# A change to a kernel

A Trainium2 kernel in raw Bass. Each change is traced through the code before it is run; then its result is given, and at the end why.

## The kernel

This version passes the check below. Parts that the changes do not touch are left out, as marked.

~~~python
from contextlib import ExitStack
import concourse.bass as bass
import numpy as np
from concourse import mybir
P = 128
B, CH, H, W = 16, 512, 24, 12
S = H * W
T = B * S
KC = CH // P
HID, INNER, NS, RANK = 192, 384, 16, 48
HH = HID // 2
JC = INNER // P
L = 9
NT = B * L
TT = NT // 2
IB = B // 2
ROWT = S // 3
NROW = T // ROWT
XG = 8
GR = 6
NG = NROW // GR
XR = 3 * GR
TILES = T // P
E0, I0 = 4, 512
E1, I1 = 8, 256
CN = 288
NC = T // E0 // CN
EJ = TILES // E0
PIECE = 1024
PE0 = KC * (2 * I0 + CH) // PIECE
PE1 = (KC * 2 * I1 + 2 * CH) // PIECE
NP0, NP1 = E0 * PE0, E1 * PE1
MT = 2 * TILES + E1
ZT = 4
XSR = 4
GRING = 4
TB = (6, 7, 0)
RB = (6, 0)
RC = 256
def metaformer(nc, x, c_mat, c_ind, c_up, c_rout, pe_W, vec_hid, in_W, vec_inner, a_log, xproj, dt_W, out_W,
               w_ffn, router, out):
    f32, f32r, i32 = mybir.dt.float32, mybir.dt.float32r, mybir.dt.int32
    ALU, ACT, AX = mybir.AluOpType, mybir.ActivationFunctionType, mybir.AxisListType
    ds = bass.ds
    bc_dram = nc.dram_tensor("bc_dram", (2, 2 * NS, NT), f32, kind="Internal").ap()
    stat_dram = nc.dram_tensor("stat_dram", (2, E0, EJ * P), f32, kind="Internal").ap()
    xs_dram = nc.dram_tensor("xs_dram", (MT * P, CH), f32, kind="Internal").ap()
    y_dram = nc.dram_tensor("y_dram", (MT * P, CH), f32, kind="Internal").ap()
    ctx = ExitStack()
    with ctx:
        def sb(name, shape, dt=f32, life=ctx):
            return life.enter_context(nc.sbuf_tensor("sb_" + name, shape, dt))
        def sem(name):
            return ctx.enter_context(nc.semaphore(name))
        X = sb("X", [P, KC, T])
        mats = sb("mats", [P, 3, P])
        ident, ones, triu = mats[:, 0, :], mats[:, 1, :], mats[:, 2, :]
        eps = sb("eps", [P, 2])
        zero = sb("zero", [P, P])
        raw = sb("raw", [P, 2, PIECE])
        MV = sb("MV", [P, NROW, 2])
        ST6 = sb("ST6", [P, 2, GR, 6])
        SD = sb("SD", [P, NROW])
        RS = sb("RS", [P, NROW])
        PS = ctx.enter_context(nc.psum_tensor("ps", [P, 8, 512], f32))
        mix = ExitStack()
        before = nc.sbuf_bytes_remaining
        score = sb("score", [P, 2, TILES], f32, mix)
        pos = sb("pos", [P, 2, TILES], i32, mix)
        tile_expert = sb("tile_expert", [P, MT], i32, mix)
        tile_end = sb("tile_end", [P, E1], i32, mix)
        kept = before - nc.sbuf_bytes_remaining
        tables = ExitStack()
        R = {n: sb("R_" + n, [P, TILES, E1], f32, tables)
# ... lines 75 to 83 left out
        MR = sb("MR", [P, 2 * TILES], f32, mix)
# ... lines 85 to 116 left out
        ind = sb("ind", [ROWT, 3], f32, patch)
        RI = sb("RI", [ROWT, NROW, 3], f32, patch)
        RM = sb("RM", [ROWT, NROW, 3], f32, patch)
# ... lines 120 to 124 left out
        Bb = sb("Bb", [P, 2 * NS, NT], f32, body)
        a1 = sb("a1", [P, 2, NS, NT], f32, body)
        body.close()
        moe_in = ExitStack()
        XN = sb("XN", [P, TILES, CH], f32, moe_in)
        rout = sb("rout", [P, E1 + TILES + MT + E1 * TILES], f32, moe_in)
        e8 = {n: sb("e_" + n, [P, E1], f32, moe_in) for n in ("nt", "end", "base")}
        tcmp = sb("tcmp", [P, MT, E1 - 1], f32, moe_in)
        texp = sb("texp", [P, MT], f32, moe_in)
        nmr = sb("nmr", [P, TILES], f32, moe_in)
        eyeR = sb("eyeR", [P, KC, P + E1], f32, moe_in)
        rw = eyeR[:, :, P:]
        logits = sb("logits", [P, TILES, E1], f32, moe_in)
        moe_in_end = nc.sbuf_bytes_remaining
        moe_in.close()
        mix.close()
        ffn0 = ExitStack()
        w0 = [None, sb("w0_1", [P, 2, PE0 * PIECE], f32r, ffn0)]
        rmb = sb("rmb", [P, 2, CN], f32, ffn0)
# ... lines 144 to 152 left out
        ffn1 = ExitStack()
        sb("pad2", [P, kept // 4], f32, ffn1)
        xs = sb("xs", [P, XSR, CH], f32, ffn1)
# ... lines 156 to 161 left out
        ysb = sb("ysb", [P, 2, CH], f32, ffn1)
# ... lines 163 to 166 left out
        W1B = 2 * 2 * PE1 * PIECE * 4
        assert moe_in_end >= W1B // 2 and nc.sbuf_bytes_remaining >= W1B
        sb("pad1", [P, (nc.sbuf_bytes_remaining - W1B) // 4], f32, ffn1)
        w1 = sb("w1", [P, 2, 2, 2 * PE1, 512], f32r, ffn1)
        ffn1.close()
        Xe = X[:, :, :].rearrange("p k (t e) -> p k e t", e=E0)
        w8 = rout[:, 0:E1]
        j128 = rout[:, E1:E1 + TILES]
        iMT = rout[:, E1 + TILES:E1 + TILES + MT]
        jmask = rout[:, E1 + TILES + MT:]
        one8 = ones[:, 0:E1]
        consts, filled = sem("consts"), sem("filled")
        x_loaded = [sem(f"x_loaded_{g}") for g in range(XG)]
        mixw, upm = sem("mix_weights"), sem("up_matrix")
        tp_ready, xtok_ready = sem("tp_ready"), sem("xtok_ready")
# ... lines 182 to 194 left out
        lt_ready, lt_free, lst_done, lmv_done = sem("lt_ready"), sem("lt_free"), sem("lst_done"), sem("lmv_done")
        lsd_ready, mr_ready = sem("lsd_ready"), sem("mr_ready")
# ... lines 197 to 204 left out
        dn_ready, dn_free = sem("dn_ready"), sem("dn_free")
        wb_ready, wb_sb, rw_ready = sem("wb_ready"), sem("wb_sb"), sem("rw_ready")
        logits_ready, r_e, r_O, r_pre, r_tot = (sem("logits_ready"), sem("router_exp"), sem("router_onehot"),
                                               sem("router_prefix"), sem("router_totals"))
        routed, rexp_in, xnorm, nmr_ready = sem("routed"), sem("rexp_in"), sem("xnorm"), sem("nmr_ready")
        scattered = sem("scattered")
        w1_ready, slot_free = sem("w1_ready"), sem("slot_free")
        xs_loaded = [sem(f"xs_loaded_{r}") for r in range(XSR)]
        t_ready, xt_hi, xt_ready = sem("t_ready"), sem("xt_hi"), sem("xt_ready")
        g_up, sgt_ready, h_ready = sem("g_up"), sem("sgt_ready"), sem("h_ready")
        th_ready, ht_hi, ht_ready = sem("th_ready"), sem("ht_hi"), sem("ht_ready")
        d_ready, y_out, y_stored = sem("d_ready"), sem("y_out"), [sem("y_stored_0"), sem("y_stored_1")]
        g_loaded = [sem(f"g_loaded_{r}") for r in range(GRING)]
        gs_ready, gt_ready = sem("gs_ready"), sem("gt_ready")
        f_ready, f_added, stored = sem("f_ready"), sem("f_added"), sem("stored")
        def behind(engine, signal, i):
            if not isinstance(i, int) or i >= 2:
                engine.wait_ge(signal, i - 1)
        def router_banks(t):
            return PS[:, RB[t % 2]:RB[t % 2] + 2, :].rearrange("p b (h n) -> p (b h) n", n=RC)
# ... lines 225 to 228 left out
        def _(sp):
            sp.dma_start(mats[:, :, :], c_mat).then_inc(consts, 16)
            def load_mix_weights(l):
                for dst, src in ((ind[:, :], c_ind), (peW[:, :, :], pe_W[l]), (inW[:, :, :], in_W[l]),
                                 (vinn[:, :, :], vec_inner[l]), (alog[:, :, :], a_log[l]),
                                 (xpW[:, :, :], xproj[l]), (dtW[:, :], dt_W[l]), (outW[:, :, :], out_W[l])):
                    sp.dma_start(dst, src).then_inc(mixw, 16)
                sp.dma_start(vhid[:, :, :], vec_hid[l:l + 1].broadcast_to((TT, 3, HID))).then_inc(mixw, 16)
                sp.dma_start(upS[:, :, :], c_up).then_inc(mixw, 16)
            def exchange(l):
                sp.wait_ge(bc_ready, l + 1)
                sp.dma_start(bc_dram[l], bc[:, :]).then_inc(bc_out, 16)
                sp.wait_ge(bc_out, l * 16 + 16)
                sp.wait_ge(p_ready, l * 2 + 2)
                sp.dma_start(Bb[:, :, :], bc_dram[l:l + 1].broadcast_to((P, 2 * NS, NT))).then_inc(bc_in, 16)
            for b in range(B):
                if b == 2:
                    load_mix_weights(0)
                sp.dma_start(X[:, :, b * S:(b + 1) * S], x[b].rearrange("(k p) s -> p k s", p=P))\
                    .then_inc(x_loaded[b // (B // XG)], 16)
            sp.wait_ge(dve, 2)
            exchange(0)
            zrow = xs_dram.rearrange("(m p z) c -> m p (z c)", z=ZT, p=P)
            with sp.Fori(0, MT // ZT) as m:
                sp.dma_start(zrow[ds(m, 1)].rearrange("m p (a c) -> p (m a) c", c=P),
                             zero[:, :].unsqueeze(1).broadcast_to((P, ZT * CH // P, P))).then_inc(filled, 16)
            sp.wait_ge(statT_ready, 1)
            sp.dma_start(stat_dram.rearrange("a e (j t) -> (a e j) t", t=P), statT[:, :]).then_inc(stats_out, 16)
            sp.wait_ge(stats_out, 16)
            with sp.Fori(0, E0) as e:
                for c in range(NC):
                    sp.wait_ge(rm_free, e * NC + c + 1)
                    sp.dma_start(rmb[:, :, :],
                                 stat_dram[:, ds(e, 1), c * CN:(c + 1) * CN].rearrange("a e n -> e a n")
                                 .broadcast_to((P, 2, CN))).then_inc(rm_loaded, 16)
            sp.wait_ge(dn_free, E0 * NC + 1)
            load_mix_weights(1)
            exchange(1)
            sp.wait_ge(y_ready, 2)
            sp.dma_start(rw, router).then_inc(upm, 16)
            sp.wait_ge(up_added, 2 * B + 2 * B)
            sp.wait_ge(g_ready, 2 + 2)
            sp.dma_start(rout[:, :], c_rout).then_inc(upm, 16)
            sp.wait_ge(scattered, 16 * 2 * TILES)
            xs_t = xs_dram.rearrange("(m p) c -> m p c", p=P)
            y_t = y_dram.rearrange("(m p) c -> m p c", p=P)
            def load(i, r):
                if not isinstance(i, int):
                    sp.wait_ge(t_ready, i - (XSR - 1))
                sp.dma_start(xs[:, r:r + 1, :], xs_t[i:i + 1].rearrange("m p c -> p m c") if isinstance(i, int)
                             else xs_t[ds(i, 1)].rearrange("m p c -> p m c")).then_inc(xs_loaded[r], 16)
            def store(i, r):
                sp.wait_ge(y_out, i + 1)
                sp.dma_start(y_t[ds(i, 1)].rearrange("m p c -> p m c"), ysb[:, r:r + 1, :]).then_inc(y_stored[r], 16)
            for i in range(XSR):
                load(i, i)
            with sp.Fori(0, MT // XSR - 1) as g:
                for r in range(XSR):
                    load(g * XSR + (r + XSR), r)
                    store(g * XSR + r, r % 2)
            for r in range(XSR):
                store(MT - XSR + r, r % 2)
            for b in range(B):
                sp.wait_ge(f_added, -(-S * (b + 1) // P))
                sp.dma_start(out[b].rearrange("(k p) s -> p k s", p=P), X[:, :, b * S:(b + 1) * S])\
# ... lines 294 to 296 left out
        def _(pool):
            def split(p, dst_h, dst_l):
                r = p % 2
                pool.wait_ge(raw_loaded[r], 16 * (p // 2 + 1))
                pool.tensor_copy(dst_h, raw[:, r, :]).then_inc(split_step, 1)
                pool.wait_ge(split_step, 2 * p + 1)
                pool.tensor_tensor(dst_l, raw[:, r, :], dst_h.bitcast(f32), ALU.subtract).then_inc(split_step, 1)
                pool.wait_ge(split_step, 2 * p + 2)
                if p + 2 < NP0 + NP1:
                    pool.dma_start(raw[:, r, :], w_ffn[p + 2]).then_inc(raw_loaded[r], 16)
            def scan_inputs(l):
                pool.wait_ge(du_ready, l + 1)
                pool.wait_ge(bc_in, l * 16 + 16)
                for j in range(JC):
                    if j >= 2:
                        pool.wait_ge(scanned, l * JC + j - 1)
                    pool.tensor_tensor(db[:, j % 2, :, :], du[:, j:j + 1, :].broadcast_to((P, NS, NT)),
                                       Bb[:, 0:NS, :], ALU.mult).then_inc(db_ready, 1)
            pool.dma_start(raw[:, 0, :], w_ffn[0]).then_inc(raw_loaded[0], 16)
            pool.dma_start(raw[:, 1, :], w_ffn[1]).then_inc(raw_loaded[1], 16)
            scan_inputs(0)
            pool.wait_ge(y_ready, 1)
            for e in range(E0):
                if e == 1:
                    pool.wait_ge(stats_out, 16)
                if e >= 2:
                    pool.wait_ge(dn_ready, (e - 1) * NC)
                for q in range(PE0):
                    p = e * PE0 + q
                    split(p, *(w0[e % 2][:, a, q * PIECE:(q + 1) * PIECE] for a in range(2)))
                pool.sem_inc(w0_ready, 1)
            scan_inputs(1)
            def split_expert(e):
                for q in range(PE1):
                    split(NP0 + e * PE1 + q, *(w1[:, 1 - e % 2, a, 2 * q:2 * q + 2, :].rearrange("p k n -> p (k n)")
                                               for a in range(2)))
                pool.sem_inc(w1_ready, 1)
            pool.wait_ge(y_ready, 2)
            split_expert(0)
            pool.wait_ge(routed, 2)
            pool.wait_ge(filled, 16 * (MT // ZT))
            for t in range(TILES):
                pool.wait_ge(xnorm, t + 1)
                for k in range(2):
                    pool.indirect_dma_start(
                        xs_dram, bass.IndirectOffsetOnAxis(ap=pos[:, k, t:t + 1], axis=0), XN[:, t, :], None)\
                        .then_inc(scattered, 16)
            pool.wait_ge(scattered, 16 * 2 * TILES)
            for e in range(1, E1):
                if e >= 2:
                    end = pool.value_load(tile_end[0:1, e - 2:e - 1], min_val=1, max_val=MT)
                    pool.wait_ge(d_ready, end)
                    pool.sem_inc(slot_free, 1)
                split_expert(e)
            for r in range(2):
                pool.wait_ge(y_stored[r], 16 * (MT // 2))
            for t in range(TILES):
                if t >= GRING:
                    pool.wait_ge(gt_ready, t - GRING + 1)
                for k, g in enumerate((g1, g2)):
                    pool.indirect_dma_start(
# ... lines 358 to 360 left out
        def _(pe):
# ... lines 362 to 507 left out
            def router_tile(t):
                pe.wait_ge(up_added, 2 * B + 2 * images_before(P * (t + 1)))
                if t >= 2:
                    pe.wait_ge(logits_ready, t - 1)
                for k in range(KC):
                    at = k % 2 * RC
                    last = pe.matmul(PS[:, RB[t % 2] + k // 2, at:at + P + E1], X[:, k, t * P:(t + 1) * P],
                                     eyeR[:, k, :], start=True, stop=True)
                last.then_inc(lt_ready, 1)
# ... lines 517 to 526 left out
            O = R["O"][:, :, :].rearrange("p t e -> p (t e)")
            pe.matmul(PS[:, 2, 0:TILES * E1], triu, O, start=True, stop=True).then_inc(r_pre, 1)
            pe.matmul(PS[:, 3, 0:TILES * E1], ones, O, start=True, stop=True).then_inc(r_pre, 1)
            pe.wait_ge(routed, 2)
            def transposes(i, turn, r, s):
                pe.wait_ge(xs_loaded[r], 16 * turn + 16)
                behind(pe, xt_ready, i)
                for k in range(KC):
                    last = pe.transpose(PS[:, s, k * P:(k + 1) * P], xs[:, r, k * P:(k + 1) * P], ident)
                last.then_inc(t_ready, 1)
            def slot_of(i):
                e = pe.value_load(tile_expert[0:1, i:i + 1] if isinstance(i, int) else tile_expert[0:1, ds(i, 1)],
                                  min_val=0, max_val=E1 - 1)
                return e, (e + 1) % 2
            def gate_up(i, s, slot, ks):
                for k in ks:
                    wh = w1[:, ds(slot, 1), 0, k, :]
                    wl = w1[:, ds(slot, 1), 1, k, :]
                    pe.matmul(PS[:, 2 + s, :], xtH[:, s, k, :], wh, start=k == 0, stop=False)
                    pe.matmul(PS[:, 2 + s, :], xtL[:, s, k, :], wh, start=False, stop=False)
                    last = pe.matmul(PS[:, 2 + s, :], xtH[:, s, k, :], wl, start=False, stop=k == KC - 1)
                return last
# ... lines 549 to 554 left out
            def down(i, s, slot):
                pe.wait_ge(ht_ready, i + 1)
                behind(pe, y_out, i)
                for k in range(2):
                    wh = w1[:, ds(slot, 1), 0, KC + k, :]
                    wl = w1[:, ds(slot, 1), 1, KC + k, :]
                    pe.matmul(PS[:, 6 + s, :], htH[:, s, k, :], wh, start=k == 0, stop=False)
                    pe.matmul(PS[:, 6 + s, :], htL[:, s, k, :], wh, start=False, stop=False)
                    last = pe.matmul(PS[:, 6 + s, :], htH[:, s, k, :], wl, start=False, stop=k == 1)
                last.then_inc(d_ready, 1)
            def step(i, s, r_next, turn_next, first=False, last=False):
                if not last:
                    transposes(i + 1, turn_next, r_next, 1 - s)
                e, slot = slot_of(i)
                pe.wait_ge(w1_ready, e + 1)
                pe.wait_ge(xt_ready, i + 1)
                behind(pe, h_ready, i)
                gate_up(i, s, slot, (0, 1))
                if not first:
                    hidden_transposes(i - 1, 1 - s)
                gate_up(i, s, slot, (2, 3)).then_inc(g_up, 1)
                if not first:
                    _, before = slot_of(i - 1)
                    down(i - 1, 1 - s, before)
# ... lines 579 to 597 left out
        def _(act):
# ... lines 599 to 659 left out
            act.wait_ge(wb_ready, 1)
            act.activation(wbar[:, :], PS[:, 1, 0:E1], ACT.Copy, scale=1.0 / CH).then_inc(wb_sb, 1)
            act.wait_ge(g_ready, 2 + 2)
            for t in range(TILES):
                act.wait_ge(lt_ready, TILES + t + 1)
                act.activation(XN[:, t, :].rearrange("p (k n) -> p k n", n=P), router_banks(t)[:, :, 0:P], ACT.Copy)\
                    .then_inc(lt_free, 1)
            act.wait_ge(lmv_done, TILES + TILES)
            act.activation(SD[:, 0:TILES], MV[:, 0:TILES, 1], ACT.Sqrt, bias=eps[:, 1:2]).then_inc(lsd_ready, 1)
            act.wait_ge(rexp_in, 1)
            act.activation(R["e"][:, :, :], R["t"][:, :, :], ACT.Exp).then_inc(r_e, 1)
            act.wait_ge(r_pre, 2)
            act.activation(scT["tot"][:, :, :], PS[:, 3, 0:TILES * E1].rearrange("p (t e) -> p e t", e=E1), ACT.Copy)\
                .then_inc(r_tot, 1)
            act.wait_ge(nmr_ready, 1)
            for t in range(TILES):
                act.activation(XN[:, t, :], XN[:, t, :], ACT.Identity, scale=RS[:, t:t + 1], bias=nmr[:, t:t + 1])\
                    .then_inc(xnorm, 1)
            def x_hi(i, s):
                act.wait_ge(t_ready, i + 1)
                behind(act, g_up, i)
                act.activation(xtH[:, s, :, :], PS[:, s, :].rearrange("p (k n) -> p k n", n=P), ACT.Copy)\
                    .then_inc(xt_hi, 1)
            def silu(i, s):
                act.wait_ge(g_up, i + 1)
                behind(act, h_ready, i)
                act.activation(sgt[:, s, :], PS[:, 2 + s, 0:512:2], ACT.Silu).then_inc(sgt_ready, 1)
# ... lines 687 to 691 left out
            def y_copy(i, s, turn):
                act.wait_ge(d_ready, i + 1)
                if turn is not None:
                    act.wait_ge(y_stored[s], turn * 16)
                act.activation(ysb[:, s, :], PS[:, 6 + s, :], ACT.Copy).then_inc(y_out, 1)
            def step(i, s, turn, first=False, last=False):
                if not last:
                    x_hi(i + 1, 1 - s)
                if not first:
                    h_hi(i - 1, 1 - s)
                silu(i, s)
                if not first:
                    y_copy(i - 1, 1 - s, turn)
            act.wait_ge(scattered, 16 * 2 * TILES)
            x_hi(0, 0)
            step(0, 0, None, first=True)
            step(1, 1, None)
# ... lines 709 to 724 left out
        def _(v):
            steps = [0]
            def link(ins):
                steps[0] += 1
                ins.then_inc(dve, 1)
                v.wait_ge(dve, steps[0])
            def count(ins):
                steps[0] += 1
                return ins.then_inc(dve, 1)
            link(v.memset(zero[:, :], 0.0))
            link(v.memset(eps[:, 0:1], 1e-6))
            link(v.memset(eps[:, 1:2], 1e-5))
            def patch_weights(l, g):
                sl = slice(g * GR, (g + 1) * GR)
                v.wait_ge(mv_done, l * NROW + (g + 1) * GR)
                v.wait_ge(sd_ready, l * NG + g + 1)
                link(v.reciprocal(RS[0:ROWT, sl], SD[0:ROWT, sl]))
                ins = v.tensor_tensor(RI[:, sl, :], RS[0:ROWT, sl].unsqueeze(2).broadcast_to((ROWT, GR, 3)),
                                      ind[:, :].unsqueeze(1).broadcast_to((ROWT, GR, 3)), ALU.mult)
                ins.then_inc(ri_ready, 1)
                v.wait_ge(ri_ready, l * 2 * NG + 2 * g + 1)
                v.tensor_tensor(RM[:, sl, :], RI[:, sl, :],
                                MV[0:ROWT, sl, 0].unsqueeze(2).broadcast_to((ROWT, GR, 3)), ALU.mult)\
                    .then_inc(ri_ready, 1)
# ... lines 749 to 767 left out
            def mixer(l):
# ... lines 769 to 780 left out
                link(v.tensor_tensor(tk[:, :, :], tk[:, :, :], vhid[:, 1:2, :].broadcast_to((TT, 2, HID)), ALU.mult))
                v.tensor_tensor(tk[:, :, :], tk[:, :, :], vhid[:, 2:3, :].broadcast_to((TT, 2, HID)), ALU.add)\
                    .then_inc(tk_ready, 1)
                forget = lambda s: a1[:, s, :, :].rearrange("p n (b t) -> p (n b) t", t=L)[:, :, 0:1]
                link(v.memset(forget(0), 0.0))
                v.memset(forget(1), 0.0).then_inc(a1_zero, 1)
                v.wait_ge(xz_ready, l * 2 + 1)
# ... lines 788 to 841 left out
            def add_upsampled(l, b):
                for half in range(2):
                    v.wait_ge(up_ready, l * 2 * B + 2 * b + half + 1)
                    dst = X[:, 2 * half:2 * half + 2, b * S:(b + 1) * S]
                    v.tensor_tensor(dst, dst, PS[:, 2 + 2 * half:4 + 2 * half, 0:S], ALU.add).then_inc(up_added, 1)
            def token_stats(l, q, src, at, read):
                v.bn_stats(ST6[:, (q // GR) % 2, q % GR, :], src).then_inc(read, 1)
                if q % GR == GR - 1:
                    v.wait_ge(read, q + 1)
                    for i in range(q + 1 - GR, q + 1):
                        v.bn_aggr(MV[:, at(i), :], ST6[:, (i // GR) % 2, i % GR, :]).then_inc(lmv_done, 1)
# ... lines 853 to 918 left out
            chunk(E0 * NC - 1, 1, last=True)
            v.wait_ge(dn_free, E0 * NC + 1)
            patches(1)
            mixer(1)
            v.wait_ge(wb_sb, 1)
            v.wait_ge(upm, 16)
            link(v.tensor_copy(eyeR[:, :, 0:P], ident.unsqueeze(1).broadcast_to((P, KC, P))))
            v.tensor_tensor(rw, rw, wbar[:, :].unsqueeze(1).broadcast_to((P, KC, E1)), ALU.subtract)\
                .then_inc(rw_ready, 1)
            def router_tile(t):
                v.wait_ge(lt_free, TILES + t + 1)
                v.tensor_reduce(logits[:, t, :], router_banks(t)[:, :, P:P + E1].rearrange("p k e -> p e k"), AX.X,
                                ALU.add).then_inc(logits_ready, 1)
                token_stats(1, t, XN[:, t, :], lambda i: i, lst_done)
            t = 0
            for b in range(B):
                add_upsampled(1, b)
                while t < TILES and images_before(P * (t + 1)) <= b:
                    router_tile(t)
                    t += 1
            while t < TILES:
                router_tile(t)
                t += 1
            v.wait_ge(lmv_done, 2 * TILES)
            v.wait_ge(lsd_ready, 2)
            link(v.reciprocal(RS[:, 0:TILES], SD[:, 0:TILES]))
            v.scalar_tensor_tensor(nmr[:, :], MV[:, 0:TILES, 0], -1.0, RS[:, 0:TILES], ALU.mult, ALU.mult)\
                .then_inc(nmr_ready, 1)
            full = (P, TILES, E1)
            by_tile = lambda ap: ap.unsqueeze(2).broadcast_to(full)
            by_expert = lambda ap: ap.unsqueeze(1).broadcast_to(full)
            A = {n: ap[:, :, :] for n, ap in R.items()}
            Q = {n: ap[:, :] for n, ap in q36.items()}
            v.wait_ge(logits_ready, TILES)
            v.wait_ge(upm, 32)
            link(v.tensor_tensor(A["log"], logits[:, :, :],
                                 by_tile(RS[:, 0:TILES]), ALU.mult))
            link(v.tensor_reduce(Q["mx"], A["log"], AX.X, ALU.max))
            v.tensor_tensor(A["t"], A["log"], by_tile(Q["mx"]), ALU.subtract).then_inc(rexp_in, 1)
            v.wait_ge(r_e, 1)
            link(v.tensor_reduce(Q["sm"], A["e"], AX.X, ALU.add))
# ... lines 960 to 996 left out
            for k, oh in enumerate(("oh1", "oh2")):
                link(v.tensor_tensor(A["t"], A["pe"], A[oh], ALU.mult))
                link(v.tensor_reduce(Q["pf"], A["t"], AX.X, ALU.add))
                link(v.tensor_copy(pos[:, k, :], Q["pf"]))
                v.sem_inc(routed, 1)
            def x_lo(i, s):
                v.wait_ge(xt_hi, i + 1)
                v.tensor_tensor(xtL[:, s, :, :], PS[:, s, :].rearrange("p (k n) -> p k n", n=P),
                                xtH[:, s, :, :].bitcast(f32), ALU.subtract).then_inc(xt_ready, 1)
            def hidden(i, s):
                v.wait_ge(sgt_ready, i + 1)
                behind(v, th_ready, i)
                v.tensor_tensor(hh[:, s, :], sgt[:, s, :], PS[:, 2 + s, 1:512:2], ALU.mult).then_inc(h_ready, 1)
            def h_lo(i, s):
                v.wait_ge(ht_hi, i + 1)
                v.tensor_tensor(htL[:, s, :, :], PS[:, 4 + s, 0:2 * P].rearrange("p (k n) -> p k n", n=P),
                                htH[:, s, :, :].bitcast(f32), ALU.subtract).then_inc(ht_ready, 1)
            def step(i, s, first=False, last=False):
                if not last:
                    x_lo(i + 1, 1 - s)
                if not first:
                    h_lo(i - 1, 1 - s)
                hidden(i, s)
            v.wait_ge(scattered, 16 * 2 * TILES)
            x_lo(0, 0)
            step(0, 0, first=True)
            step(1, 1)
# ... lines 1024 to 1043 left out
def bilinear():
    def axis(n):
        at = np.maximum((np.arange(n, dtype=np.float32) + np.float32(0.5)) * np.float32(3 / n) - np.float32(0.5), 0)
        i0 = np.minimum(np.floor(at).astype(np.int32), 2)
        i1 = np.minimum(i0 + 1, 2)
        w = at - i0.astype(np.float32)
        m = np.zeros((3, n), np.float32)
        for o in range(n):
            m[i0[o], o] += 1 - w[o]
            m[i1[o], o] += w[o]
        return m
    return np.einsum("ay,bx->abyx", axis(H), axis(W)).reshape(L, S)
def constants():
    mats = np.stack([np.eye(P), np.ones((P, P)), np.triu(np.ones((P, P)), 1)], 1).astype(np.float32)
    token = np.arange(ROWT)
    ind = (((token % W) // (W // 3))[:, None] == np.arange(3)).astype(np.float32) / (H // 3 * W // 3)
    up = np.zeros((IB, L, IB, S), np.float32)
    for b in range(IB):
        up[b, :, b] = bilinear()
    mask = np.ones((E1, TILES), np.float32)
    mask[:, 0] = 0
    row = np.concatenate([E1 - np.arange(E1), P * np.arange(TILES), np.arange(MT), mask.ravel()]).astype(np.float32)
    return {"c_mat": mats, "c_ind": ind, "c_up": up.reshape(TT, IB, S), "c_rout": np.tile(row, (P, 1))}
def kernel(**inputs):
    import concourse.bacc as bacc
    from concourse.bass_utils import run_bass_kernel_spmd
    def both(name):
        return [np.asarray(inputs[f"L{l}_conv_{name}"]) for l in range(2)]
    def rows(a, n):
        return a.reshape(n, a.shape[0] // n, *a.shape[1:]).swapaxes(0, 1)
    arrays = {"x": np.asarray(inputs["x"]).reshape(B, CH, S)}
    arrays |= constants()
    arrays["pe_W"] = np.stack([rows(a, KC) for a in both("pe_W")])
    arrays["vec_hid"] = np.stack([np.stack(v) for v in zip(both("pe_b"), both("ln_g"), both("ln_b"))])
    arrays["in_W"] = np.stack([rows(a, 2) for a in both("in_W")])
    arrays["vec_inner"] = np.stack([
        rows(np.concatenate([w.reshape(INNER, 3), cb[:, None], tb[:, None], d[:, None]], 1), JC)
        for w, cb, tb, d in zip(both("conv_w"), both("conv_b"), both("dt_b"), both("D_param"))])
    arrays["a_log"] = np.stack([rows(a, JC) for a in both("A_log")])
    arrays["xproj"] = np.stack([rows(a, JC) for a in both("xproj_W")])
    arrays["dt_W"] = np.stack(both("dt_W"))
    arrays["out_W"] = np.stack([rows(a, JC) for a in both("out_W")])
    gu0, dn0 = np.asarray(inputs["L0_ffn_gate_up_proj"]), np.asarray(inputs["L0_ffn_down_proj"])
    gu1, dn1 = np.asarray(inputs["L1_ffn_expert_gate_up"]), np.asarray(inputs["L1_ffn_expert_down"])
    def pieces(a, n):
        e, r, c = a.shape
        return a.reshape(e, n, r // (n * P), P, c).swapaxes(2, 3).reshape(e, n, P, PIECE)
    w0 = np.concatenate([pieces(gu0, KC), pieces(dn0, 2)], 1).reshape(NP0, P, PIECE)
    w1 = np.concatenate([pieces(gu1, 2), pieces(dn1, 1)], 1).reshape(NP1, P, PIECE)
    arrays["w_ffn"] = np.concatenate([w0, w1])
    arrays["router"] = rows(np.asarray(inputs["L1_ffn_router_gate"]).T, KC)
    nc = bacc.Bacc("TRN2", target_bir_lowering=False, num_devices=1)
    data, args = {}, []
    for name, a in arrays.items():
        a = np.ascontiguousarray(a)
        data[f"in_{name}"] = a
        args.append(nc.dram_tensor(f"in_{name}", a.shape, mybir.dt.from_np(a.dtype), kind="ExternalInput").ap())
    args.append(nc.dram_tensor("out_x", (B, CH, S), mybir.dt.float32, kind="ExternalOutput").ap())
    metaformer(nc, *args)
    r = run_bass_kernel_spmd(nc, [data], core_ids=[0])
    return r.results[0]["out_x"].reshape(B, CH, H, W)
~~~

## The check

Each version is built for the chip and then run in the instruction-level simulator with its race detector on. The run must end, and the outputs must be finite and agree with the reference within bounds. A version can fail by a data race, a semaphore race, a deadlock, NaN or inf, wrong values, a read of memory that it has not written, or a refusal by the build. The simulator fills memory that was never written with NaN and refuses most reads of bytes that still belong to an earlier tile. The race detector takes semaphore waits and drains, with what follows from them, as order. Queue order serves between TensorE's matmuls and transposes, except in the row-tile case below; on another engine it does not order a compute instruction's write after an earlier compute instruction's read, whatever the distance. It also counts as data races, when nothing orders them, two engines on one PSUM bank and 32-partition quadrant, reads included; two matmuls from different row tiles of one tiling mode into one bank and quadrant; and two Pool instructions in which different Q7 cores both read or both write the same 16 partitions, the cores being counted from each operand's start partition. A wait on an engine's compute instruction covers its earlier compute instructions. Most reads of SBUF or PSUM bytes last written under another tensor's name are refused, padding included.

## Change 1, to the kernel above

~~~diff
--- before.py
+++ after.py
@@ -31,7 +31,9 @@
 PE1 = (KC * 2 * I1 + 2 * CH) // PIECE
 NP0, NP1 = E0 * PE0, E1 * PE1
 MT = 2 * TILES + E1
-ZT = 4
+EARLY = 4 * PE1
+ROUND = 1.5 * 2 ** 23
+HALF = T // 2
 XSR = 4
 GRING = 4
 TB = (6, 7, 0)
@@ -44,7 +46,8 @@
     ds = bass.ds
     bc_dram = nc.dram_tensor("bc_dram", (2, 2 * NS, NT), f32, kind="Internal").ap()
     stat_dram = nc.dram_tensor("stat_dram", (2, E0, EJ * P), f32, kind="Internal").ap()
-    xs_dram = nc.dram_tensor("xs_dram", (MT * P, CH), f32, kind="Internal").ap()
+    w1_dram = nc.dram_tensor("w1_dram", (NP1, P, 2, PIECE), f32, kind="Internal").ap()
+    xn_dram = nc.dram_tensor("xn_dram", (T, CH), f32, kind="Internal").ap()
     y_dram = nc.dram_tensor("y_dram", (MT * P, CH), f32, kind="Internal").ap()
     ctx = ExitStack()
     with ctx:
@@ -56,7 +59,6 @@
         mats = sb("mats", [P, 3, P])
         ident, ones, triu = mats[:, 0, :], mats[:, 1, :], mats[:, 2, :]
         eps = sb("eps", [P, 2])
-        zero = sb("zero", [P, P])
         raw = sb("raw", [P, 2, PIECE])
         MV = sb("MV", [P, NROW, 2])
         ST6 = sb("ST6", [P, 2, GR, 6])
@@ -67,6 +69,8 @@
         before = nc.sbuf_bytes_remaining
         score = sb("score", [P, 2, TILES], f32, mix)
         pos = sb("pos", [P, 2, TILES], i32, mix)
+        source = sb("source", [P, MT], i32, mix)
+        gather_at = sb("gather_at", [P, XSR], i32, mix)
         tile_expert = sb("tile_expert", [P, MT], i32, mix)
         tile_end = sb("tile_end", [P, E1], i32, mix)
         kept = before - nc.sbuf_bytes_remaining
@@ -125,9 +129,16 @@
         Bb = sb("Bb", [P, 2 * NS, NT], f32, body)
         a1 = sb("a1", [P, 2, NS, NT], f32, body)
         body.close()
+        late = ExitStack()
+        sb("pad3", [P, (nc.sbuf_bytes_remaining - 4 * PIECE * 4) // 4], f32, late)
+        pieces = sb("pieces", [P, 2, 2, PIECE], f32r, late)
+        late.close()
         moe_in = ExitStack()
         XN = sb("XN", [P, TILES, CH], f32, moe_in)
-        rout = sb("rout", [P, E1 + TILES + MT + E1 * TILES], f32, moe_in)
+        rout = sb("rout", [P, E1 + TILES + MT + E1 * TILES + P + TILES], f32, moe_in)
+        row_s = sb("row_s", [P, 2, TILES], f32, moe_in)
+        row_m = sb("row_m", [P, 2, TILES], f32, moe_in)
+        found = sb("found", [P, 2, MT], f32, moe_in)
         e8 = {n: sb("e_" + n, [P, E1], f32, moe_in) for n in ("nt", "end", "base")}
         tcmp = sb("tcmp", [P, MT, E1 - 1], f32, moe_in)
         texp = sb("texp", [P, MT], f32, moe_in)
@@ -137,6 +148,11 @@
         logits = sb("logits", [P, TILES, E1], f32, moe_in)
         moe_in_end = nc.sbuf_bytes_remaining
         moe_in.close()
+        invert = ExitStack()
+        oh_s = sb("oh_s", [P, 2, TILES, P], f32r, invert)
+        oh_m = sb("oh_m", [P, 2, TILES, MT], f32r, invert)
+        assert 2 * TILES * (P + MT) <= TILES * CH
+        invert.close()
         mix.close()
         ffn0 = ExitStack()
         w0 = [None, sb("w0_1", [P, 2, PE0 * PIECE], f32r, ffn0)]
@@ -167,15 +183,17 @@
         W1B = 2 * 2 * PE1 * PIECE * 4
         assert moe_in_end >= W1B // 2 and nc.sbuf_bytes_remaining >= W1B
         sb("pad1", [P, (nc.sbuf_bytes_remaining - W1B) // 4], f32, ffn1)
-        w1 = sb("w1", [P, 2, 2, 2 * PE1, 512], f32r, ffn1)
+        w1 = sb("w1", [P, 2, PE1, 2 * PIECE], f32r, ffn1)
         ffn1.close()
         Xe = X[:, :, :].rearrange("p k (t e) -> p k e t", e=E0)
         w8 = rout[:, 0:E1]
         j128 = rout[:, E1:E1 + TILES]
         iMT = rout[:, E1 + TILES:E1 + TILES + MT]
-        jmask = rout[:, E1 + TILES + MT:]
+        jmask = rout[:, E1 + TILES + MT:E1 + TILES + MT + E1 * TILES]
+        i128 = rout[:, -P - TILES:-TILES]
+        number = rout[:, -TILES:]
         one8 = ones[:, 0:E1]
-        consts, filled = sem("consts"), sem("filled")
+        consts = sem("consts")
         x_loaded = [sem(f"x_loaded_{g}") for g in range(XG)]
         mixw, upm = sem("mix_weights"), sem("up_matrix")
         tp_ready, xtok_ready = sem("tp_ready"), sem("xtok_ready")
@@ -207,8 +225,12 @@
         logits_ready, r_e, r_O, r_pre, r_tot = (sem("logits_ready"), sem("router_exp"), sem("router_onehot"),
                                                sem("router_prefix"), sem("router_totals"))
         routed, rexp_in, xnorm, nmr_ready = sem("routed"), sem("rexp_in"), sem("xnorm"), sem("nmr_ready")
-        scattered = sem("scattered")
-        w1_ready, slot_free = sem("w1_ready"), sem("slot_free")
+        xn_stored = sem("xn_stored")
+        oh_s_ready, oh_m_ready, oh_numbered = sem("oh_s_ready"), sem("oh_m_ready"), sem("oh_numbered")
+        inverted, source_ready = sem("inverted"), sem("source_ready")
+        at_ready, gather_go = sem("at_ready"), sem("gather_go")
+        w1_stored = [sem("w1_stored_0"), sem("w1_stored_1")]
+        w1_loaded, w1_ready, slot_free = sem("w1_loaded"), sem("w1_ready"), sem("slot_free")
         xs_loaded = [sem(f"xs_loaded_{r}") for r in range(XSR)]
         t_ready, xt_hi, xt_ready = sem("t_ready"), sem("xt_hi"), sem("xt_ready")
         g_up, sgt_ready, h_ready = sem("g_up"), sem("sgt_ready"), sem("h_ready")
@@ -246,12 +268,7 @@
                     load_mix_weights(0)
                 sp.dma_start(X[:, :, b * S:(b + 1) * S], x[b].rearrange("(k p) s -> p k s", p=P))\
                     .then_inc(x_loaded[b // (B // XG)], 16)
-            sp.wait_ge(dve, 2)
             exchange(0)
-            zrow = xs_dram.rearrange("(m p z) c -> m p (z c)", z=ZT, p=P)
-            with sp.Fori(0, MT // ZT) as m:
-                sp.dma_start(zrow[ds(m, 1)].rearrange("m p (a c) -> p (m a) c", c=P),
-                             zero[:, :].unsqueeze(1).broadcast_to((P, ZT * CH // P, P))).then_inc(filled, 16)
             sp.wait_ge(statT_ready, 1)
             sp.dma_start(stat_dram.rearrange("a e (j t) -> (a e j) t", t=P), statT[:, :]).then_inc(stats_out, 16)
             sp.wait_ge(stats_out, 16)
@@ -269,25 +286,24 @@
             sp.wait_ge(up_added, 2 * B + 2 * B)
             sp.wait_ge(g_ready, 2 + 2)
             sp.dma_start(rout[:, :], c_rout).then_inc(upm, 16)
-            sp.wait_ge(scattered, 16 * 2 * TILES)
-            xs_t = xs_dram.rearrange("(m p) c -> m p c", p=P)
-            y_t = y_dram.rearrange("(m p) c -> m p c", p=P)
-            def load(i, r):
-                if not isinstance(i, int):
-                    sp.wait_ge(t_ready, i - (XSR - 1))
-                sp.dma_start(xs[:, r:r + 1, :], xs_t[i:i + 1].rearrange("m p c -> p m c") if isinstance(i, int)
-                             else xs_t[ds(i, 1)].rearrange("m p c -> p m c")).then_inc(xs_loaded[r], 16)
-            def store(i, r):
-                sp.wait_ge(y_out, i + 1)
-                sp.dma_start(y_t[ds(i, 1)].rearrange("m p c -> p m c"), ysb[:, r:r + 1, :]).then_inc(y_stored[r], 16)
-            for i in range(XSR):
-                load(i, i)
-            with sp.Fori(0, MT // XSR - 1) as g:
-                for r in range(XSR):
-                    load(g * XSR + (r + XSR), r)
-                    store(g * XSR + r, r % 2)
-            for r in range(XSR):
-                store(MT - XSR + r, r % 2)
+            for g in range(TILES // GR):
+                sp.wait_ge(xnorm, (g + 1) * GR)
+                sp.dma_start(xn_dram[g * GR * P:(g + 1) * GR * P].rearrange("(t p) c -> p t c", p=P),
+                             XN[:, g * GR:(g + 1) * GR, :]).then_inc(xn_stored, 16)
+            for e in range(E1):
+                if e == 0:
+                    for r in range(2):
+                        sp.wait_ge(w1_stored[r], 16 * (NP1 // 2))
+                elif e == 1:
+                    sp.wait_ge(source_ready, 1)
+                else:
+                    end = sp.value_load(tile_end[0:1, e - 2:e - 1], min_val=1, max_val=MT)
+                    sp.wait_ge(d_ready, end)
+                    sp.sem_inc(slot_free, 1)
+                sp.dma_start(w1[:, 1 - e % 2, :, :].bitcast(f32),
+                             w1_dram[e * PE1:(e + 1) * PE1].rearrange("q p a n -> p q (a n)")).then_inc(w1_loaded, 16)
+                sp.wait_ge(w1_loaded, 16 * (e + 1))
+                sp.sem_inc(w1_ready, 1)
             for b in range(B):
                 sp.wait_ge(f_added, -(-S * (b + 1) // P))
                 sp.dma_start(out[b].rearrange("(k p) s -> p k s", p=P), X[:, :, b * S:(b + 1) * S])\
@@ -304,6 +320,11 @@
                 pool.wait_ge(split_step, 2 * p + 2)
                 if p + 2 < NP0 + NP1:
                     pool.dma_start(raw[:, r, :], w_ffn[p + 2]).then_inc(raw_loaded[r], 16)
+            def split_store(n):
+                if n >= 2:
+                    pool.wait_ge(w1_stored[n % 2], 16 * (n // 2))
+                split(NP0 + n, pieces[:, n % 2, 0, :], pieces[:, n % 2, 1, :])
+                pool.dma_start(w1_dram[n], pieces[:, n % 2, :, :].bitcast(f32)).then_inc(w1_stored[n % 2], 16)
             def scan_inputs(l):
                 pool.wait_ge(du_ready, l + 1)
                 pool.wait_ge(bc_in, l * 16 + 16)
@@ -325,29 +346,42 @@
                     p = e * PE0 + q
                     split(p, *(w0[e % 2][:, a, q * PIECE:(q + 1) * PIECE] for a in range(2)))
                 pool.sem_inc(w0_ready, 1)
+            pool.wait_ge(dn_ready, E0 * NC)
+            for n in range(EARLY):
+                split_store(n)
             scan_inputs(1)
-            def split_expert(e):
-                for q in range(PE1):
-                    split(NP0 + e * PE1 + q, *(w1[:, 1 - e % 2, a, 2 * q:2 * q + 2, :].rearrange("p k n -> p (k n)")
-                                               for a in range(2)))
-                pool.sem_inc(w1_ready, 1)
             pool.wait_ge(y_ready, 2)
-            split_expert(0)
-            pool.wait_ge(routed, 2)
-            pool.wait_ge(filled, 16 * (MT // ZT))
-            for t in range(TILES):
-                pool.wait_ge(xnorm, t + 1)
-                for k in range(2):
-                    pool.indirect_dma_start(
-                        xs_dram, bass.IndirectOffsetOnAxis(ap=pos[:, k, t:t + 1], axis=0), XN[:, t, :], None)\
-                        .then_inc(scattered, 16)
-            pool.wait_ge(scattered, 16 * 2 * TILES)
-            for e in range(1, E1):
-                if e >= 2:
-                    end = pool.value_load(tile_end[0:1, e - 2:e - 1], min_val=1, max_val=MT)
-                    pool.wait_ge(d_ready, end)
-                    pool.sem_inc(slot_free, 1)
-                split_expert(e)
+            for n in range(EARLY, NP1):
+                split_store(n)
+            pool.wait_ge(upm, 32)
+            for n in range(2 * E0):
+                k, sl = n // E0, slice(n % E0 * EJ, (n % E0 + 1) * EJ)
+                pool.wait_ge(oh_m_ready, n + 1)
+                pool.tensor_tensor(oh_m[:, k, sl, :], oh_m[:, k, sl, :].bitcast(f32),
+                                   number[:, sl].unsqueeze(2).broadcast_to((P, EJ, MT)), ALU.mult)                    .then_inc(oh_numbered, 1)
+            y_t = y_dram.rearrange("(m p) c -> m p c", p=P)
+            def gather(i, r):
+                if not isinstance(i, int):
+                    pool.wait_ge(t_ready, i - (XSR - 1))
+                pool.tensor_copy(gather_at[:, r:r + 1], source[:, i:i + 1] if isinstance(i, int) else
+                                 source[:, ds(i, 1)]).then_inc(at_ready, 1)
+                pool.wait_ge(at_ready, i + 1)
+                pool.sem_inc(gather_go, 1)
+                pool.indirect_dma_start(xs[:, r, :], None, xn_dram,
+                                        bass.IndirectOffsetOnAxis(ap=gather_at[:, r:r + 1], axis=0))                    .then_inc(xs_loaded[r], 16)
+            def store(i, r):
+                pool.wait_ge(y_out, i + 1)
+                pool.dma_start(y_t[ds(i, 1)].rearrange("m p c -> p m c"), ysb[:, r:r + 1, :])\
+                    .then_inc(y_stored[r], 16)
+            pool.wait_ge(source_ready, 1)
+            for i in range(XSR):
+                gather(i, i)
+            with pool.Fori(0, MT // XSR - 1) as g:
+                for r in range(XSR):
+                    gather(g * XSR + (r + XSR), r)
+                    store(g * XSR + r, r % 2)
+            for r in range(XSR):
+                store(MT - XSR + r, r % 2)
             for r in range(2):
                 pool.wait_ge(y_stored[r], 16 * (MT // 2))
             for t in range(TILES):
@@ -527,7 +561,15 @@
             O = R["O"][:, :, :].rearrange("p t e -> p (t e)")
             pe.matmul(PS[:, 2, 0:TILES * E1], triu, O, start=True, stop=True).then_inc(r_pre, 1)
             pe.matmul(PS[:, 3, 0:TILES * E1], ones, O, start=True, stop=True).then_inc(r_pre, 1)
-            pe.wait_ge(routed, 2)
+            for k in range(2):
+                for t in range(TILES):
+                    if t % EJ == 0:
+                        pe.wait_ge(oh_s_ready, k * E0 + t // EJ + 1)
+                        pe.wait_ge(oh_numbered, k * E0 + t // EJ + 1)
+                    last = pe.matmul(PS[:, 4, 0:MT], oh_s[:, k, t, :], oh_m[:, k, t, :],
+                                     start=k == 0 and t == 0, stop=k == 1 and t == TILES - 1)
+            last.then_inc(inverted, 1)
+            pe.wait_ge(source_ready, 1)
             def transposes(i, turn, r, s):
                 pe.wait_ge(xs_loaded[r], 16 * turn + 16)
                 behind(pe, xt_ready, i)
@@ -538,10 +580,13 @@
                 e = pe.value_load(tile_expert[0:1, i:i + 1] if isinstance(i, int) else tile_expert[0:1, ds(i, 1)],
                                   min_val=0, max_val=E1 - 1)
                 return e, (e + 1) % 2
+            def w1_chunk(slot, part, k):
+                at = part * PIECE + k % 2 * 512
+                return w1[:, ds(slot, 1), k // 2, at:at + 512]
             def gate_up(i, s, slot, ks):
                 for k in ks:
-                    wh = w1[:, ds(slot, 1), 0, k, :]
-                    wl = w1[:, ds(slot, 1), 1, k, :]
+                    wh = w1_chunk(slot, 0, k)
+                    wl = w1_chunk(slot, 1, k)
                     pe.matmul(PS[:, 2 + s, :], xtH[:, s, k, :], wh, start=k == 0, stop=False)
                     pe.matmul(PS[:, 2 + s, :], xtL[:, s, k, :], wh, start=False, stop=False)
                     last = pe.matmul(PS[:, 2 + s, :], xtH[:, s, k, :], wl, start=False, stop=k == KC - 1)
@@ -556,8 +601,8 @@
                 pe.wait_ge(ht_ready, i + 1)
                 behind(pe, y_out, i)
                 for k in range(2):
-                    wh = w1[:, ds(slot, 1), 0, KC + k, :]
-                    wl = w1[:, ds(slot, 1), 1, KC + k, :]
+                    wh = w1_chunk(slot, 0, KC + k)
+                    wl = w1_chunk(slot, 1, KC + k)
                     pe.matmul(PS[:, 6 + s, :], htH[:, s, k, :], wh, start=k == 0, stop=False)
                     pe.matmul(PS[:, 6 + s, :], htL[:, s, k, :], wh, start=False, stop=False)
                     last = pe.matmul(PS[:, 6 + s, :], htH[:, s, k, :], wl, start=False, stop=k == 1)
@@ -660,21 +705,29 @@
             act.wait_ge(wb_ready, 1)
             act.activation(wbar[:, :], PS[:, 1, 0:E1], ACT.Copy, scale=1.0 / CH).then_inc(wb_sb, 1)
             act.wait_ge(g_ready, 2 + 2)
+            def finish(g):
+                if g < TILES // GR:
+                    act.wait_ge(lmv_done, TILES + (g + 1) * GR)
+                    act.activation(SD[:, g * GR:(g + 1) * GR], MV[:, g * GR:(g + 1) * GR, 1], ACT.Sqrt,
+                                   bias=eps[:, 1:2]).then_inc(lsd_ready, 1)
+                if g:
+                    act.wait_ge(nmr_ready, g)
+                    for t in range((g - 1) * GR, g * GR):
+                        act.activation(XN[:, t, :], XN[:, t, :], ACT.Identity, scale=RS[:, t:t + 1],
+                                       bias=nmr[:, t:t + 1]).then_inc(xnorm, 1)
             for t in range(TILES):
                 act.wait_ge(lt_ready, TILES + t + 1)
                 act.activation(XN[:, t, :].rearrange("p (k n) -> p k n", n=P), router_banks(t)[:, :, 0:P], ACT.Copy)\
                     .then_inc(lt_free, 1)
-            act.wait_ge(lmv_done, TILES + TILES)
-            act.activation(SD[:, 0:TILES], MV[:, 0:TILES, 1], ACT.Sqrt, bias=eps[:, 1:2]).then_inc(lsd_ready, 1)
+                if t >= GR and t % GR == GR - 1:
+                    finish(t // GR - 1)
+            finish(TILES // GR - 1)
+            finish(TILES // GR)
             act.wait_ge(rexp_in, 1)
             act.activation(R["e"][:, :, :], R["t"][:, :, :], ACT.Exp).then_inc(r_e, 1)
             act.wait_ge(r_pre, 2)
             act.activation(scT["tot"][:, :, :], PS[:, 3, 0:TILES * E1].rearrange("p (t e) -> p e t", e=E1), ACT.Copy)\
                 .then_inc(r_tot, 1)
-            act.wait_ge(nmr_ready, 1)
-            for t in range(TILES):
-                act.activation(XN[:, t, :], XN[:, t, :], ACT.Identity, scale=RS[:, t:t + 1], bias=nmr[:, t:t + 1])\
-                    .then_inc(xnorm, 1)
             def x_hi(i, s):
                 act.wait_ge(t_ready, i + 1)
                 behind(act, g_up, i)
@@ -702,7 +755,7 @@
                 silu(i, s)
                 if not first:
                     y_copy(i - 1, 1 - s, turn)
-            act.wait_ge(scattered, 16 * 2 * TILES)
+            act.wait_ge(source_ready, 1)
             x_hi(0, 0)
             step(0, 0, None, first=True)
             step(1, 1, None)
@@ -731,7 +784,6 @@
             def count(ins):
                 steps[0] += 1
                 return ins.then_inc(dve, 1)
-            link(v.memset(zero[:, :], 0.0))
             link(v.memset(eps[:, 0:1], 1e-6))
             link(v.memset(eps[:, 1:2], 1e-5))
             def patch_weights(l, g):
@@ -781,6 +833,9 @@
                 link(v.tensor_tensor(tk[:, :, :], tk[:, :, :], vhid[:, 1:2, :].broadcast_to((TT, 2, HID)), ALU.mult))
                 v.tensor_tensor(tk[:, :, :], tk[:, :, :], vhid[:, 2:3, :].broadcast_to((TT, 2, HID)), ALU.add)\
                     .then_inc(tk_ready, 1)
+                if l:
+                    for r in range(2):
+                        v.wait_ge(w1_stored[r], 16 * (EARLY // 2))
                 forget = lambda s: a1[:, s, :, :].rearrange("p n (b t) -> p (n b) t", t=L)[:, :, 0:1]
                 link(v.memset(forget(0), 0.0))
                 v.memset(forget(1), 0.0).then_inc(a1_zero, 1)
@@ -925,11 +980,19 @@
             link(v.tensor_copy(eyeR[:, :, 0:P], ident.unsqueeze(1).broadcast_to((P, KC, P))))
             v.tensor_tensor(rw, rw, wbar[:, :].unsqueeze(1).broadcast_to((P, KC, E1)), ALU.subtract)\
                 .then_inc(rw_ready, 1)
+            def finish(g):
+                sl = slice(g * GR, (g + 1) * GR)
+                v.wait_ge(lsd_ready, g + 2)
+                link(v.reciprocal(RS[:, sl], SD[:, sl]))
+                v.scalar_tensor_tensor(nmr[:, sl], MV[:, sl, 0], -1.0, RS[:, sl], ALU.mult, ALU.mult)\
+                    .then_inc(nmr_ready, 1)
             def router_tile(t):
                 v.wait_ge(lt_free, TILES + t + 1)
                 v.tensor_reduce(logits[:, t, :], router_banks(t)[:, :, P:P + E1].rearrange("p k e -> p e k"), AX.X,
                                 ALU.add).then_inc(logits_ready, 1)
                 token_stats(1, t, XN[:, t, :], lambda i: i, lst_done)
+                if t >= GR and t % GR == GR - 1:
+                    finish(t // GR - 1)
             t = 0
             for b in range(B):
                 add_upsampled(1, b)
@@ -939,11 +1002,7 @@
             while t < TILES:
                 router_tile(t)
                 t += 1
-            v.wait_ge(lmv_done, 2 * TILES)
-            v.wait_ge(lsd_ready, 2)
-            link(v.reciprocal(RS[:, 0:TILES], SD[:, 0:TILES]))
-            v.scalar_tensor_tensor(nmr[:, :], MV[:, 0:TILES, 0], -1.0, RS[:, 0:TILES], ALU.mult, ALU.mult)\
-                .then_inc(nmr_ready, 1)
+            finish(TILES // GR - 1)
             full = (P, TILES, E1)
             by_tile = lambda ap: ap.unsqueeze(2).broadcast_to(full)
             by_expert = lambda ap: ap.unsqueeze(1).broadcast_to(full)
@@ -998,7 +1057,22 @@
                 link(v.tensor_tensor(A["t"], A["pe"], A[oh], ALU.mult))
                 link(v.tensor_reduce(Q["pf"], A["t"], AX.X, ALU.add))
                 link(v.tensor_copy(pos[:, k, :], Q["pf"]))
-                v.sem_inc(routed, 1)
+                link(v.tensor_scalar(row_m[:, k, :], Q["pf"], 1.0 / P, (1 - P) / (2.0 * P), ALU.mult, ALU.add))
+                link(v.tensor_scalar(row_m[:, k, :], row_m[:, k, :], ROUND, None, ALU.add))
+                link(v.tensor_scalar(row_m[:, k, :], row_m[:, k, :], ROUND, None, ALU.subtract))
+                link(v.scalar_tensor_tensor(row_s[:, k, :], row_m[:, k, :], -float(P), Q["pf"], ALU.mult, ALU.add))
+            v.wait_ge(xn_stored, 16 * (TILES // GR))
+            for n in range(2 * E0):
+                k, sl = n // E0, slice(n % E0 * EJ, (n % E0 + 1) * EJ)
+                for oh, index, row, size, signal in ((oh_m, iMT, row_m, MT, oh_m_ready), (oh_s, i128, row_s, P, oh_s_ready)):
+                    v.tensor_tensor(oh[:, k, sl, :], index.unsqueeze(1).broadcast_to((P, EJ, size)),
+                                    row[:, k, sl].unsqueeze(2).broadcast_to((P, EJ, size)), ALU.is_equal)                        .then_inc(signal, 1)
+            v.wait_ge(inverted, 1)
+            link(v.tensor_scalar(found[:, 0, :], PS[:, 4, 0:MT], 0.0, None, ALU.is_gt))
+            link(v.scalar_tensor_tensor(found[:, 1, :], PS[:, 4, 0:MT], float(HALF), found[:, 0, :],
+                                        ALU.add, ALU.subtract))
+            v.tensor_copy(source[:, :], found[:, 1, :]).then_inc(source_ready, 1)
+            v.wait_ge(source_ready, 1)
             def x_lo(i, s):
                 v.wait_ge(xt_hi, i + 1)
                 v.tensor_tensor(xtL[:, s, :, :], PS[:, s, :].rearrange("p (k n) -> p k n", n=P),
@@ -1017,7 +1091,6 @@
                 if not first:
                     h_lo(i - 1, 1 - s)
                 hidden(i, s)
-            v.wait_ge(scattered, 16 * 2 * TILES)
             x_lo(0, 0)
             step(0, 0, first=True)
             step(1, 1)
@@ -1062,8 +1135,11 @@
         up[b, :, b] = bilinear()
     mask = np.ones((E1, TILES), np.float32)
     mask[:, 0] = 0
-    row = np.concatenate([E1 - np.arange(E1), P * np.arange(TILES), np.arange(MT), mask.ravel()]).astype(np.float32)
-    return {"c_mat": mats, "c_ind": ind, "c_up": up.reshape(TT, IB, S), "c_rout": np.tile(row, (P, 1))}
+    row = np.concatenate([E1 - np.arange(E1), P * np.arange(TILES), np.arange(MT), mask.ravel(), np.arange(P)]).astype(np.float32)
+    token = P * np.arange(TILES) + np.arange(P)[:, None]
+    number = token - HALF + (token >= HALF)
+    rout = np.concatenate([np.tile(row, (P, 1)), number], 1).astype(np.float32)
+    return {"c_mat": mats, "c_ind": ind, "c_up": up.reshape(TT, IB, S), "c_rout": rout}
 def kernel(**inputs):
     import concourse.bacc as bacc
     from concourse.bass_utils import run_bass_kernel_spmd
~~~

### Trace

**Step 1. The diff in order.**
- Constants: ZT goes; EARLY = 4*3 = 12, ROUND = 1.5*2^23, HALF = 2304.
- DRAM: xs_dram becomes w1_dram (24,128,2,1024) and xn_dram (4608,512).
- SBUF: zero goes; source, gather_at (both inside `kept`), pieces (top 16 KiB), row_s, row_m, found, oh_s and oh_m (over XN) come; rout grows to 576 columns; w1 becomes [P,2,3,2048].
- Semaphores: filled and scattered go; xn_stored, the oh_* ones, inverted, source_ready, at_ready, gather_go, w1_stored[2] and w1_loaded come.
- SP: loses the zero fill and the xs/y traffic; gains xn stores and w1 loads.
- Pool: split_store, oh_m times number, gathers, y stores.
- PE: 72 matmuls into bank 4; w1_chunk.
- ACT and DVE: statistics finished per group of 6 tiles; DVE also gets rows, one-hots, source and a w1_stored wait.
- Host: c_rout gains 0..127 and number.

**Step 2. pieces.** With n=0, split(24) writes slot 0, waits split_step 50, then issues the store. With n=2 the wait is w1_stored[0] >= 16; with n=23, w1_stored[1] >= 176. One store per semaphore is in flight, so no partial count can satisfy a wait. The raw prefetch `p + 2 < NP0 + NP1` is untouched and p still runs in order.

**Step 3. Whose bytes does pieces cover?** `pad3` leaves exactly 16384 bytes at the top. a1, the last body tensor, is 2*16*144*4 = 18432 bytes, so of body only a1 can be hit. The early twelve start after `pool.wait_ge(dn_ready, E0 * NC)`, when the last down matmul has consumed the FFN inputs. DVE waits w1_stored >= 96 on both semaphores (six stores each) before it clears a1. The other twelve follow `y_ready, 2`, where split_expert(0) formerly wrote the same top bytes. The remaining a1 writers and the full layer-0 layout lie in left-out lines.

**Step 4. w1 loads.** Slot 1 is the top 24576 bytes. Expert 0 goes there after both w1_stored reach 192, so all 24 stores have landed, in DRAM too. Expert 1 takes slot 0, which may cover moe_in, after source_ready. Expert 2 waits d_ready for tile_end[0], then refills slot 1. Each w1_ready comes after the full w1_loaded count. SP's value_load follows source_ready, itself after DVE's table writes.
Layout: a row is q, then part, then 1024 values. k=3 gives q=1, offset 512; down k=KC+1=5 gives q=2, offset 512. That matches `pieces(gu1, 2)` and `pieces(dn1, 1)`. Both DMA sides are f32, so no cast is asked of the hardware path.

**Step 5. Can the grouped statistics deadlock?** At t=11 ACT copies the tile, waits lmv_done 42 (tile 5's group) and raises lsd_ready to 2. DVE, after router_tile(11), waits for 2 and raises nmr_ready to 1. At t=17 ACT does sqrt group 1 and waits nmr_ready 1, already reachable. At t=35 finish(4) runs on both; then DVE finish(5) wants lsd_ready 7, which ACT's finish(5) gives, and ACT finish(6) wants nmr_ready 6. No cycle. The MV read after bn_aggr is ordered through ACT's lmv_done wait; RS through `link`.

**Step 6. xn_dram.** SP waits xnorm 6, 12, ..., 36; row t*128+p takes XN[p,t]. Six stores share a semaphore, but DVE waits for the whole 96. That also orders the one-hots after every read of XN: 9216 + 5760 = 14976 floats fit inside its 18432.

**Step 7. Rows.** For position 128m+s, pf/128 - 127/256 lies within 0.4961 of m, so adding ROUND rounds to m; row_s = pf - 128m is exact. Each in-place operation is linked, and pf is read by a linked instruction before the second k overwrites it.

**Step 8. Inversion.** oh_m_ready n+1 releases Pool's in-place product, whose partitions start at 0 throughout; upm 32 covers number. PE at k=1, t=35 waits for 8 on both semaphores. The group has one start and one stop in bank 4. Bank 4's earlier reader is add_upsampled on DVE, before the one-hots. number runs -2304..-1 and 1..2304, so zero means padding. Token 2303 gives -1+2304 = 2303; token 2304 gives 1+2304-1 = 2304; padding gives 2304, a legal row. Does float32r keep 2304 exactly? Twelve significant bits are needed; the Trainium skill does not say how many it keeps, so this stays a risk. Each slot has at most one nonzero term, so the sum itself adds no error.

**Step 9. Bank 4 and the reused moe_in bytes.** Each found instruction has one PSUM input, within the Trainium skill's PSUM rule of one tensor input from PSUM. PE and ACT wait source_ready, and DVE waits on its own source_ready before xtL. Pool's product, PE's reads, SP's xn stores and DVE's table reads all precede it, so xs and xtH overwrite nothing live.

**Step 10. Gather ring.** i=0..3 fill slots. i=4 waits t_ready 1: transposes(0) waited for that DMA, so gather_at[0] and xs slot 0 are free. at_ready i+1 is waited before the DMA reads offsets. The last trip, g=18, gathers 76..79 and stores 72..75; the tail stores 76..79. store(i) needs transposes only to i+2, with gathers issued to i+4, so Pool cannot starve PE. y_stored reaches 640 each.

**Step 11. Removed waits.** The zero memset goes with its SP wait, shifting DVE step numbers by one. eps is now steps 1 and 2. A left-out ACT wait on an absolute dve count cannot be judged. The printed routed and scattered waits are replaced by source_ready; rout's use of negative slices addresses 412..539 and 540..575.

**Step 12. Space.** moe_in grows by 656 + 576 + 640 bytes and `kept` by about 350, against 512 freed. The total rests on tables in left-out lines, so the assert cannot be summed.

**Step 13. Weighing.** No printed line yields a fault. The riskiest new access is the one-hots over XN, closed by `v.wait_ge(xn_stored, 16 * (TILES // GR))`. Residual risks are a build check on float32r weights arriving by DMA, space, and float32r precision. The forecast is a pass.

Verdict before the run: it passes the check (chance of passing: 75 in 100).

### Result

The version passed the check.

## Why change 1 passed

A near version was refused by the build:

~~~text
AssertionError: tensor_tensor on nc.gpsimd: is_equal with in0 dt.float32, in1 dt.float32 and out dt.float32r has no Pool-engine datapath: with a floating-point out the Pool engine runs only pow, or add, subtract and mult on floating-point inputs (neuron-cc: NCC_IBIR766 "the Pool engine only supports pow/add/subtract/mult for float TensorTensor", or NCC_IXCG966 / NCC_IXCG083 when in0 is a 32- or 64-bit integer); use nc.vector.tensor_tensor
  line 1178, in kernel: metaformer(nc, *args)
  line 309, in metaformer: @block.gpsimd
  line 358, in _: pool.tensor_tensor(oh_s[:, k, sl, :], i128.unsqueeze(1).broadcast_to((P, EJ, P)),
~~~

From that version to this one (the hunks that bear on the fault; 2 others are left out):

~~~diff
--- before.py
+++ after.py
@@ -225,6 +227,7 @@
         routed, rexp_in, xnorm, nmr_ready = sem("routed"), sem("rexp_in"), sem("xnorm"), sem("nmr_ready")
         xn_stored = sem("xn_stored")
-        oh_s_ready, oh_m_step, inverted, source_ready = (sem("oh_s_ready"), sem("oh_m_step"), sem("inverted"),
-                                                         sem("source_ready"))
+        oh_s_ready, oh_m_ready, oh_numbered = sem("oh_s_ready"), sem("oh_m_ready"), sem("oh_numbered")
+        inverted, source_ready = sem("inverted"), sem("source_ready")
+        at_ready, gather_go = sem("at_ready"), sem("gather_go")
         w1_stored = [sem("w1_stored_0"), sem("w1_stored_1")]
         w1_loaded, w1_ready, slot_free = sem("w1_loaded"), sem("w1_ready"), sem("slot_free")
@@ -351,20 +354,20 @@
             for n in range(EARLY, NP1):
                 split_store(n)
-            pool.wait_ge(xn_stored, 16 * (TILES // GR))
-            for k in range(2):
-                pool.wait_ge(routed, k + 1)
-                for c in range(E0):
-                    sl = slice(c * EJ, (c + 1) * EJ)
-                    pool.tensor_tensor(oh_s[:, k, sl, :], i128.unsqueeze(1).broadcast_to((P, EJ, P)),
-                                       row_s[:, k, sl].unsqueeze(2).broadcast_to((P, EJ, P)), ALU.is_equal)\
-                        .then_inc(oh_s_ready, 1)
+            pool.wait_ge(upm, 32)
+            for n in range(2 * E0):
+                k, sl = n // E0, slice(n % E0 * EJ, (n % E0 + 1) * EJ)
+                pool.wait_ge(oh_m_ready, n + 1)
+                pool.tensor_tensor(oh_m[:, k, sl, :], oh_m[:, k, sl, :].bitcast(f32),
+                                   number[:, sl].unsqueeze(2).broadcast_to((P, EJ, MT)), ALU.mult)                    .then_inc(oh_numbered, 1)
             y_t = y_dram.rearrange("(m p) c -> m p c", p=P)
             def gather(i, r):
                 if not isinstance(i, int):
                     pool.wait_ge(t_ready, i - (XSR - 1))
-                pool.indirect_dma_start(
-                    xs[:, r, :], None, xn_dram,
-                    bass.IndirectOffsetOnAxis(ap=source[:, i:i + 1] if isinstance(i, int) else source[:, ds(i, 1)],
-                                              axis=0)).then_inc(xs_loaded[r], 16)
+                pool.tensor_copy(gather_at[:, r:r + 1], source[:, i:i + 1] if isinstance(i, int) else
+                                 source[:, ds(i, 1)]).then_inc(at_ready, 1)
+                pool.wait_ge(at_ready, i + 1)
+                pool.sem_inc(gather_go, 1)
+                pool.indirect_dma_start(xs[:, r, :], None, xn_dram,
+                                        bass.IndirectOffsetOnAxis(ap=gather_at[:, r:r + 1], axis=0))                    .then_inc(xs_loaded[r], 16)
             def store(i, r):
                 pool.wait_ge(y_out, i + 1)
@@ -563,5 +566,5 @@
                     if t % EJ == 0:
                         pe.wait_ge(oh_s_ready, k * E0 + t // EJ + 1)
-                        pe.wait_ge(oh_m_step, 2 * (k * E0 + t // EJ + 1))
+                        pe.wait_ge(oh_numbered, k * E0 + t // EJ + 1)
                     last = pe.matmul(PS[:, 4, 0:MT], oh_s[:, k, t, :], oh_m[:, k, t, :],
                                      start=k == 0 and t == 0, stop=k == 1 and t == TILES - 1)
@@ -1055,17 +1058,14 @@
                 link(v.tensor_reduce(Q["pf"], A["t"], AX.X, ALU.add))
                 link(v.tensor_copy(pos[:, k, :], Q["pf"]))
-                link(v.tensor_scalar(row_s[:, k, :], Q["pf"], float(P), None, ALU.mod))
-                v.sem_inc(routed, 1)
-                link(v.tensor_tensor(row_m[:, k, :], Q["pf"], row_s[:, k, :], ALU.subtract))
-                link(v.tensor_scalar(row_m[:, k, :], row_m[:, k, :], 1.0 / P, None, ALU.mult))
+                link(v.tensor_scalar(row_m[:, k, :], Q["pf"], 1.0 / P, (1 - P) / (2.0 * P), ALU.mult, ALU.add))
+                link(v.tensor_scalar(row_m[:, k, :], row_m[:, k, :], ROUND, None, ALU.add))
+                link(v.tensor_scalar(row_m[:, k, :], row_m[:, k, :], ROUND, None, ALU.subtract))
+                link(v.scalar_tensor_tensor(row_s[:, k, :], row_m[:, k, :], -float(P), Q["pf"], ALU.mult, ALU.add))
             v.wait_ge(xn_stored, 16 * (TILES // GR))
             for n in range(2 * E0):
                 k, sl = n // E0, slice(n % E0 * EJ, (n % E0 + 1) * EJ)
-                wide = (P, EJ, MT)
-                v.tensor_tensor(oh_m[:, k, sl, :], iMT.unsqueeze(1).broadcast_to(wide),
-                                row_m[:, k, sl].unsqueeze(2).broadcast_to(wide), ALU.is_equal).then_inc(oh_m_step, 1)
-                v.wait_ge(oh_m_step, 2 * n + 1)
-                v.tensor_tensor(oh_m[:, k, sl, :], oh_m[:, k, sl, :].bitcast(f32),
-                                number[:, sl].unsqueeze(2).broadcast_to(wide), ALU.mult).then_inc(oh_m_step, 1)
+                for oh, index, row, size, signal in ((oh_m, iMT, row_m, MT, oh_m_ready), (oh_s, i128, row_s, P, oh_s_ready)):
+                    v.tensor_tensor(oh[:, k, sl, :], index.unsqueeze(1).broadcast_to((P, EJ, size)),
+                                    row[:, k, sl].unsqueeze(2).broadcast_to((P, EJ, size)), ALU.is_equal)                        .then_inc(signal, 1)
             v.wait_ge(inverted, 1)
             link(v.tensor_scalar(found[:, 0, :], PS[:, 4, 0:MT], 0.0, None, ALU.is_gt))
~~~

The place most easily broken is the engine that builds the one-hots. In the near version Pool ran `pool.tensor_tensor(oh_s[:, k, sl, :], ...` with `ALU.is_equal`, and the build refused it. By the message, with a floating-point out the Pool engine runs only pow, or add, subtract and mult on floating-point inputs. That rule comes from the message, not from a skill page.

This version moves the `oh_s` comparison to DVE, where the near version already ran that of `oh_m`; both now go through `v.tensor_tensor(oh[:, k, sl, :], ...` in the loop over `oh_m` and `oh_s`. In exchange Pool takes over from DVE the `ALU.mult` of `oh_m[:, k, sl, :].bitcast(f32)` by `number`, float32 inputs with a float32r out, which the message's list allows.

The move also needs new order. DVE raises `oh_m_ready`, and Pool waits `oh_m_ready, n + 1` before the in-place product. PE waits both `oh_s_ready` and `oh_numbered`, so it reads neither an unfinished `oh_s` chunk nor an unnumbered `oh_m` chunk. `v.wait_ge(xn_stored, 16 * (TILES // GR))` keeps the one-hots off XN until all six stores have landed. This version also replaces the near version's `ALU.mod` by the ROUND arithmetic; the message does not reach that line, so whether mod would be refused is not shown.

On a chip. No chip run of this version is shown, and a pass in the simulator leaves that open.

The trace in hindsight. Step 8 comes nearest: it orders the Pool product by `oh_m_ready`, but never asks whether Pool may run that operation, the point the near run shows decides the build. Two statements in step 8 are false. "PE at k=1, t=35 waits for 8 on both semaphores": EJ is 9 and 35 % 9 is 8, so the last wait is at t=27. "keep 2304 exactly? Twelve significant bits are needed": 2304 is 9*256 and needs four bits; 2303 needs twelve.

The pass settles, for build and simulator, the doubts on space, float32r weights by DMA and precision. Steps 3, 11 and 12 lean on left-out lines.

When `tensor_tensor` work with a floating-point out moves onto the Pool engine, check each ALU operation against the pow, or add, subtract and mult on floating-point inputs, that the message allows, then check the semaphores that tie the new engine split together.
